# A change to a kernel

A Trainium2 kernel in raw Bass. Each change is traced through the code before it is run; then its result is given, and at the end why.

## The inputs

The reference program's inputs, by name, type and shape:

~~~text
L0_attn_hidden_states: float32 [2, 2048, 256]
L0_attn_wq: float32 [256, 1024]
L0_attn_wk: float32 [256, 1024]
L0_attn_wv: float32 [256, 1024]
L0_attn_wo: float32 [1024, 256]
L0_attn_rel_bias: float32 [32, 16]
L0_ffn_gate_w: float32 [8, 256]
L0_ffn_gate_b: float32 [8]
L0_ffn_expert_w: float32 [8, 256, 256]
L0_ffn_expert_b: float32 [8, 256]
~~~

## The kernel

This version passes the check below. Parts that the changes do not touch are left out, as marked.

~~~python
import numpy as np
import concourse.bass as bass
from concourse import mybir
from contextlib import ExitStack
B, S, D = 2, 2048, 256
H, DK = 16, 64
PAIRS = H // 2
NEG = -3.0e38
BUCKETS = 32
E = 8
KT = D // 128
TT = S // 128
QC = 512
CHUNKS = S // QC
QT = QC // 128
KC = S // 512
BAND = 3 * 128
EPS = 1e-5
# ... lines 19 to 25 left out
W_UNIT = 64.0
# ... lines 27 to 32 left out
def band_span(c, j):
    lo, hi = max(128 * (j - 1), QC * c), min(128 * (j + 2), QC * (c + 1))
    return (lo - QC * c, hi - QC * c, lo - 128 * (j - 1)) if lo < hi else None
# ... lines 36 to 43 left out
YJ = QT // 2
RING = 8
SLOTS = B * CHUNKS
FILLS = 3 * 4
# ... lines 48 to 53 stand in the diff
WO_AT = 15
INV_UNIT = 512.0
SQ = 16
def piece_plan(c):
# ... lines 58 to 71 left out
def jobs_of(g):
    out = []
    for s, (kind, n) in sorted(JOBS.items()):
        if kind == "proj":
            if g % CHUNKS == CHUNKS - 1:
                continue
# ... lines 78 to 83 stand in the diff
    hot = (np.arange(BUCKETS)[:, None] == bucket[None, :]).astype(np.float32)
    onehot = np.zeros((BUCKETS, 2, 512), np.float32)
    onehot[:, 0, :511] = hot[:, ::-1]
# ... lines 87 to 101 left out
def layer(nc, x, w_pairs, wo, rel_bias, gate_wT, gate_b, expert_wT, expert_bT, onehot, rows, eye, out, w_scratch, t_scratch):
# ... lines 103 to 105 left out
    with ctx:
# ... lines 107 to 110 left out
        def sem(name):
            return ctx.enter_context(nc.semaphore(name))
        xh = sb("xh", [128, KT, B * S], f16)
        xl = sb("xl", [128, KT, B * S], f16)
# ... lines 115 to 118 left out
        tab = sb("tab", [128, 2, 9, 128], f32)
# ... lines 120 to 122 left out
        acc = [sb(f"acc{n}", [128, 2, QC], f32) for n in range(2)]
# ... lines 124 to 139 left out
        ident = sb("ident", [128, 128], f32)
# ... lines 141 to 152 left out
        mv = sb("mv", [128, TT, 2], f32)
# ... lines 154 to 157 left out
        psums = sb("psums", [128, KT, TT // 4], f32)
        pooled = sb("pooled", [128, KT], f32)
        gwT = sb("gwT", [128, KT, E], f32)
        eb = sb("eb", [128, FF], f32)
        g1 = sb("g1", [1, 8, E], f32)
        gate = sb("gate", [128, E], f32)
        qh, ql, kh, kl = [[qk[:, S * (2 * n + b):S * (2 * n + b + 1)] for b in range(B)] for n in range(4)]
        xr = qk[:, :].bitcast(f32).rearrange("p (t d) -> p t d", d=D)
        twin = ew16[:, 0, 0, :].bitcast(f32).rearrange("p (h n) -> p h n", h=2)
        kd = ew16[:, 0, 1, :].rearrange("p (b n k) -> p b n k", b=B, n=2)
        ewh, ewl = ew16[:, 0, :, :], ew16[:, 1, :, :]
        pflat = prob[:, :, :, :].rearrange("p r h q -> p (r h q)")
        ewf = pflat[:, 0:KT * FF * 128].rearrange("p (k n) -> p k n", k=KT)
        ge = prob[:, :, :, :].rearrange("p r h q -> p (r h) q")
# ... lines 172 to 178 stand in the diff
        pm = pb("pm", [128, 512], f32)
        consts_in = sem("consts_in")
        rel_in = sem("rel_in")
# ... lines 182 to 188 left out
        xr_in = [sem(f"xr_in{b}") for b in range(B)]
        ew_in = sem("ew_in")
        ew_hi = sem("ew_hi")
        ew_lo = sem("ew_lo")
# ... lines 193 to 233 left out
        y_add = sem("y_add")
        y_zero = sem("y_zero")
        lnv = sem("lnv")
        ln_add = sem("ln_add")
        ln_sq = sem("ln_sq")
        xn_ready = sem("xn_ready")
        tr_ready = sem("tr_ready")
        xh_a = sem("xh_a")
        xl_v = sem("xl_v")
        res = sem("res")
        gv = sem("gv")
        g_log = sem("g_log")
# ... lines 246 to 257 stand in the diff
        def step_of(n):
            g, s = divmod(n % STEPS, TT)
            return g, s, key_tiles(g % CHUNKS)[s]
# ... lines 261 to 269 left out
        def _(sp):
# ... lines 271 to 298 left out
            def inverse_in(G):
                sp.wait_ge(den_row, G + 1)
                for h in range(2):
                    sp.dma_start(den_c[32 * h:32 * h + 32, :], den_s[64 * h:64 * h + 1, :].rearrange("o (a b) -> o a b", b=SQ)).then_inc(den_in, 16)
                sp.wait_ge(inv_hi, G + 1)
                sp.wait_ge(inv_lo, G + 1)
                sp.wait_ge(inv_ready, G + 1)
                for n in range(2):
                    for h in range(2):
                        sp.dma_start(inv_r[2 * n + h:2 * n + h + 1, :].rearrange("o (a b) -> o a b", b=SQ),
                                     inv16[32 * h:32 * h + 32, n, :]).then_inc(inv_in, 16)
            max_in(0, 0)
            with sp.Fori(0, PAIRS) as i:
# ... lines 312 to 318 left out
                sp.dma_start(t2f[:, :, :], t_scratch[1, bass.ds(2 * i + 2, 2), :, :].rearrange("h p u -> p h u")).then_inc(t2_in, 16)
                sp.wait_ge(wo_lo, i + 1)
                sp.dma_start(wo_s[:, :], wo[bass.ds(i * 128, 128), :]).then_inc(wo_in, 16)
# ... lines 322 to 348 stand in the diff
                nc.gpsimd.tensor_tensor(inv16[:, 1, :], inv_c[:, :], inv16[:, 0, :], ALU.subtract).then_inc(inv_lo, 1)
            with pool.Fori(0, PAIRS) as i:
                for n in range(STEPS):
                    g, s, _ = step_of(n)
# ... lines 353 to 362 left out
                    nc.gpsimd.tensor_tensor(acc[g % 2][:, :, :], a, prob[:, n % RING, :, :], ALU.add).then_inc(sum_p, 1)
                    if s == REST_AT:
                        rest_of_inverse(G)
            rest_of_inverse(G_ALL)
        @block.tensor
        def _(pe):
            def transposes(k):
                for g in range(GROUPS):
                    n = k * GROUPS + g
                    pe.wait_ge(xn_ready, n + 1)
                    if n >= 2:
                        pe.wait_ge(xh_a, KT * (n - 1))
                        pe.wait_ge(xl_v, KT * (n - 1))
# ... lines 376 to 382 stand in the diff
                    cols = slice(S * b + QC * (f % 4), S * b + QC * (f % 4) + QC)
                    terms = [(w[:, f // 4, k, :], t[:, k, cols]) for k in range(KT) for w, t in ((wh, xh), (wl, xh), (wh, xl))]
                    for n, (w, t) in enumerate(terms):
                        last = nc.tensor.matmul(bank, w, t, start=(n == 0), stop=(n == len(terms) - 1))
                else:
                    for t in range(4):
                        at = S * b + 128 * (4 * (f - 8) + t)
                        terms = [(t_[:, k, at:at + 128], w[:, 2, k, :]) for k in range(KT) for w, t_ in ((wh, xh), (wl, xh), (wh, xl))]
                        for n, (t_, w) in enumerate(terms):
                            last = nc.tensor.matmul(bank[:, 128 * t:128 * t + 128], t_, w, start=(n == 0), stop=(n == len(terms) - 1))
                last.then_inc(fill, 1)
# ... lines 394 to 405 left out
            def scores(n):
# ... lines 407 to 409 left out
                terms = [(kh[b][:, keys], qh[b][:, queries]), (kh[b][:, keys], ql[b][:, queries]),
# ... lines 411 to 416 left out
            def piece(G, g, u):
# ... lines 418 to 421 left out
                at = 128 * (QT * c + t)
                for h in range(2):
                    last = nc.tensor.matmul(pre[:, h, :], qh[b][64 * h:64 * h + 64, at:at + 128],
# ... lines 425 to 429 left out
            def values(i, n):
# ... lines 431 to 436 left out
                for h in range(2):
                    last = nc.tensor.matmul(po[64 * h:64 * h + 64, :], v[:, g // CHUNKS, j, 64 * h:64 * h + 64],
                                            prob[:, n % RING, h, :], start=(s == 0), stop=(s == TT - 1))
                last.then_inc(pv_done, 1)
            def denominators(G, g):
                pe.wait_ge(sum_p, (G + 1) * SUMS)
                for h in range(2):
                    last = nc.tensor.matmul(pm[64 * h:64 * h + 64, :], unit[:, :], acc[(g + 1) % 2][:, h, :], start=True, stop=True)
                last.then_inc(den_ready, 1)
# ... lines 446 to 452 stand in the diff
                        pe.wait_ge(wo_lo, loads)
                for n in range(2):
                    at = 128 * (2 * t + n)
# ... lines 456 to 462 stand in the diff
                G = i * SLOTS + g
                if kind == "den":
                    pe.wait_ge(den_row, G + 1)
                elif kind == "inv":
                    pe.wait_ge(o_lo, G + 1)
                elif kind == "y":
                    pe.wait_ge(y_add, G * YJ + n + 2)
                elif kind == "max":
                    pe.wait_ge(m_row, G + 2)
                elif n < 8:
# ... lines 473 to 552 left out
                    before = jobs(n + 1, before)
            pe.wait_ge(y_add, G_ALL * YJ + 1)
            denominators(G_ALL, 0)
            pe.wait_ge(den_row, G_ALL + 1)
# ... lines 557 to 566 stand in the diff
                if n:
                    pe.wait_ge(ft_out, n)
                for a in range(4):
                    for k in range(KT):
# ... lines 571 to 604 stand in the diff
                act.wait_ge(ln_add, k + 1)
                nc.scalar.activation(std[:, :], var[:, :], ACT.Sqrt).then_inc(ln_sq, 1)
            def high_tokens(k):
                for g in range(GROUPS):
                    act.wait_ge(tr_ready, k * GROUPS + g + 1)
                    for a in range(KT):
                        at = S * (k % B) + 512 * g
                        act.activation(xh[:, a, at:at + 512], st[:, 2 * (g % 2) + a, :], ACT.Copy,
                                       accum_out=psums[:, a, g:g + 1]).then_inc(xh_a, 1)
            def split_weights(k):
                act.wait_ge(w_in, 16 * (k + 1))
                nc.scalar.activation(wh[:, :, :, :], w3[:, :, :, :], ACT.Copy, scale=W_UNIT).then_inc(w_hi, 1)
            def high(b, f, bank, P):
# ... lines 618 to 628 left out
            def probs(i, n, bands):
                g, s, _ = step_of(n)
# ... lines 631 to 661 left out
            def high_output(G):
                act.wait_ge(o_norm, G + 1)
                act.wait_ge(y_ready, G * YJ + 1)
                nc.scalar.activation(o16[:, 0, :], pm[:, :], ACT.Copy).then_inc(o_hi, 1)
# ... lines 666 to 687 left out
            with act.Fori(0, PAIRS) as i:
                bands = 0
                def rest(n):
# ... lines 691 to 708 left out
                    for at, kind, k in jobs_of(g):
                        if at == s:
                            if kind == "den":
                                sums_of_psum(G)
                            if kind == "proj":
                                high(1 - g // CHUNKS, k, pm[:, :], i * B + g // CHUNKS + 1)
                            elif kind == "max":
                                max_row(G + 1)
                for n in range(0, STEPS, 2):
                    g, s, _ = step_of(n)
                    ahead, u = piece_at(s)
                    rise_of_piece(i * SLOTS + g + ahead, (g + ahead) % SLOTS, u)
                    for m in (n + 2, n + 3):
# ... lines 722 to 748 stand in the diff
                base = k * LN_STEPS
                for t in range(TT):
                    nc.vector.bn_stats(stats[:, t, :], src[:, TT * b + t, :]).then_inc(lnv, 1)
                dve.wait_ge(lnv, base + TT)
                for t in range(TT):
                    nc.vector.bn_aggr(mv[:, t, :], stats[:, t, :]).then_inc(lnv, 1)
                dve.wait_ge(lnv, base + 2 * TT)
                nc.vector.tensor_scalar(var[:, :], mv[:, :, 1], EPS, None, ALU.add).then_inc(ln_add, 1)
                dve.wait_ge(ln_sq, k + 1)
                nc.vector.reciprocal(rstd[:, :], std[:, :]).then_inc(lnv, 1)
                dve.wait_ge(lnv, base + 2 * TT + 1)
                nc.vector.tensor_tensor(newton[:, :], rstd[:, :], rstd[:, :], ALU.mult).then_inc(lnv, 1)
                dve.wait_ge(lnv, base + 2 * TT + 2)
                nc.vector.tensor_tensor(newton[:, :], newton[:, :], var[:, :], ALU.mult).then_inc(lnv, 1)
                dve.wait_ge(lnv, base + 2 * TT + 3)
                nc.vector.tensor_scalar(newton[:, :], newton[:, :], -0.5, 1.5, ALU.mult, ALU.add).then_inc(lnv, 1)
                dve.wait_ge(lnv, base + 2 * TT + 4)
                nc.vector.tensor_tensor(rstd[:, :], rstd[:, :], newton[:, :], ALU.mult).then_inc(lnv, 1)
                dve.wait_ge(lnv, base + 2 * TT + 5)
            def low_tokens(k, g):
                for a in range(KT):
                    n = (k * GROUPS + g) * KT + a
                    at = S * (k % B) + 512 * g
                    dve.wait_ge(xh_a, n + 1)
                    nc.vector.tensor_tensor(xl[:, a, at:at + 512], st[:, 2 * (g % 2) + a, :], xh[:, a, at:at + 512],
                                            ALU.subtract).then_inc(xl_v, 1)
            def normalise(k, ln, src, b):
                for g in range(GROUPS):
                    if k * GROUPS + g >= 2:
# ... lines 778 to 784 stand in the diff
                        low_tokens(k, g - 1)
                low_tokens(k, GROUPS - 1)
                dve.wait_ge(xn_ready, (k + 1) * GROUPS)
                nc.vector.memset(g1[0:1, 6, 0:1], 0.0).then_inc(lnv, 1)
                dve.wait_ge(lnv, ln * LN_STEPS + 2 * TT + 6)
                nc.vector.memset(g1[0:1, 6, 1:2], 0.0).then_inc(lnv, 1)
            def residual(ln, r, b):
                for t in range(TT):
                    a = TT * b + t
                    last = nc.vector.tensor_scalar(y[:, a, :], y[:, a, :], mv[:, t, 0:1], rstd[:, t:t + 1], ALU.subtract, ALU.mult)
                last.then_inc(lnv, 1)
                dve.wait_ge(lnv, ln * LN_STEPS + 2 * TT + 6)
                dve.wait_ge(xr_in[b], 16)
                for t in range(TT):
                    a = TT * b + t
                    nc.vector.tensor_tensor(xr[:, a, :], xr[:, a, :], y[:, a, :], ALU.add).then_inc(res, 1)
                dve.wait_ge(res, r * TT + TT)
                nc.vector.memset(g1[0:1, 6, 1:2], 0.0).then_inc(lnv, 1)
# ... lines 803 to 855 left out
            def band(i, n, bands):
# ... lines 857 to 859 left out
                lo, hi, at = span
# ... lines 861 to 863 left out
                o = st[:, 2 * (n % 2):2 * (n % 2) + 2, lo:hi]
                nc.vector.tensor_tensor(o, o, t1[:, :, at:at + hi - lo], ALU.add).then_inc(band_in, 1)
                return bands + 1
            def invert(G):
                dve.wait_ge(den_in, 32 * (G + 1))
                nc.vector.reciprocal(inv_c[:, :], den_c[:, :]).then_inc(den_inv, 1)
            def normalise_output(G):
                dve.wait_ge(inv_ready, G + 2)
                dve.wait_ge(o_out, G + 1)
                nc.vector.tensor_tensor(pm[:, :], o_raw[:, :], pm[:, :], ALU.mult).then_inc(o_norm, 1)
            def low_output(G):
                dve.wait_ge(o_hi, G + 1)
                nc.vector.tensor_tensor(o16[:, 1, :], pm[:, :], o16[:, 0, :], ALU.subtract).then_inc(o_lo, 1)
# ... lines 877 to 888 stand in the diff
            nc.vector.tensor_tensor(far[:, 2, :], far[:, 0, :], far[:, 1, :], ALU.subtract).then_inc(set_v, 1)
            dve.wait_ge(set_v, 2)
            nc.vector.tensor_copy(far16[:, :], far[:, 2, :]).then_inc(set_v, 1)
# ... lines 892 to 894 left out
            nc.vector.tensor_tensor(far[:, 4, :], far[:, 2, :], far[:, 3, :], ALU.subtract).then_inc(set_v, 1)
            dve.wait_ge(set_v, 5)
            nc.vector.tensor_scalar(far[:, 5, :], far[:, 3, :], rowc[:, 9:10], None, ALU.mult).then_inc(set_v, 1)
            dve.wait_ge(set_v, 6)
            for to, heads in ((0, H), (H, 2)):
                nc.vector.scalar_tensor_tensor(farv[:, 0, to:to + heads], far[:, 4, 0:heads], rowc[:, 10:11],
                                               far[:, 5, 0:heads], ALU.mult, ALU.add).then_inc(set_v, 1)
# ... lines 902 to 931 left out
            with dve.Fori(0, PAIRS) as i:
# ... lines 933 to 943 left out
                def rest(n):
                    g, s, _ = step_of(n)
# ... lines 946 to 952 left out
                    for at, kind, k in jobs_of(g):
                        if at == s:
                            if kind == "proj":
                                if k < 8:
                                    low(1 - g // CHUNKS, k, pm[:, :], i * B + g // CHUNKS + 1)
                            elif kind == "inv":
                                normalise_output(G)
                            elif kind == "y":
                                add_output(G, g, k)
                for n in range(0, STEPS, 2):
                    if n % TT == LOW_AT:
                        low_output(i * SLOTS + n // TT)
                    next_maximum(n)
                    bands = band(i, n + 2, bands)
                    next_maximum(n + 1)
# ... lines 968 to 989 stand in the diff
                nc.vector.tensor_copy(g1[0:1, 3, :], g1[0:1, 1, :]).then_inc(gv, 1)
                nc.vector.max(g1[0:1, 2, :], g1[0:1, 1, :]).then_inc(gv, 1)
                dve.wait_ge(gv, b * 11 + 5)
                nc.vector.tensor_scalar(g1[0:1, 4, 0:1], g1[0:1, 2, 0:1], -1.0, None, ALU.mult).then_inc(gv, 1)
                nc.vector.tensor_scalar(g1[0:1, 3, :], g1[0:1, 1, :], g1[0:1, 2, 1:2], None, ALU.is_ge).then_inc(gv, 1)
                dve.wait_ge(gv, b * 11 + 7)
                dve.wait_ge(g_exp, b + 1)
                nc.vector.tensor_tensor(g1[0:1, 5, :], g1[0:1, 5, :], g1[0:1, 3, :], ALU.mult).then_inc(gv, 1)
                dve.wait_ge(gv, b * 11 + 8)
                nc.vector.reduce_sum(g1[0:1, 4, 1:2], g1[0:1, 5, :], AX.X).then_inc(gv, 1)
                dve.wait_ge(gv, b * 11 + 9)
                nc.vector.reciprocal(g1[0:1, 4, 2:3], g1[0:1, 4, 1:2]).then_inc(gv, 1)
                dve.wait_ge(gv, b * 11 + 10)
                nc.vector.tensor_scalar(g1[0:1, 7, :], g1[0:1, 5, :], g1[0:1, 4, 2:3], None, ALU.mult).then_inc(gv, 1)
# ... lines 1004 to 1031 stand in the diff
    from concourse.bass_utils import run_bass_kernel_spmd
    c = np.ascontiguousarray
    onehot, rows, eye = shape_tables()
    ew, eb = np.asarray(L0_ffn_expert_w), np.asarray(L0_ffn_expert_b)
    w = np.stack([np.asarray(a).reshape(KT, 128, PAIRS, 128) for a in (L0_attn_wq, L0_attn_wk, L0_attn_wv)])
    w = w.transpose(3, 2, 0, 1, 4).reshape(PAIRS, 128, 3 * KT * 128)
    arrays = {
        "x": c(L0_attn_hidden_states), "w_pairs": c(np.concatenate([w, w[:1]])),
        "wo": c(L0_attn_wo), "rel_bias": c(L0_attn_rel_bias),
        "gate_wT": c(np.asarray(L0_ffn_gate_w).T), "gate_b": c(np.asarray(L0_ffn_gate_b).reshape(1, E)),
        "expert_wT": c(ew.reshape(E * D, D).T), "expert_bT": c(eb.reshape(FF, 128).T),
# ... lines 1043 to 1052 left out
~~~

## The check

Each version is built for the chip and then run in the instruction-level simulator with its race detector on. The run must end, and the outputs must be finite and agree with the reference within bounds. A version can fail by a data race, a semaphore race, a deadlock, NaN or inf, wrong values, a read of memory that it has not written, or a refusal by the build. The simulator fills memory that was never written with NaN and refuses most reads of bytes that still belong to an earlier tile. The race detector takes semaphore waits and drains, with what follows from them, as order. Queue order serves between TensorE's matmuls and transposes, except in the row-tile case below; on another engine it does not order a compute instruction's write after an earlier compute instruction's read, whatever the distance. It also counts as data races, when nothing orders them, two engines on one PSUM bank and 32-partition quadrant, reads included; two matmuls from different row tiles of one tiling mode into one bank and quadrant; and two Pool instructions in which different Q7 cores both read or both write the same 16 partitions, the cores being counted from each operand's start partition. A wait on an engine's compute instruction covers its earlier compute instructions. Most reads of SBUF or PSUM bytes last written under another tensor's name are refused, padding included.

## Change 1, to the kernel above

~~~diff
--- before.py
+++ after.py
@@ -48,6 +48,11 @@
 G_ALL = SLOTS * PAIRS
 FF = E * KT
 LN_STEPS = 2 * TT + 7
+LN_RES = [2, 4]
+LN_FF = [3, 5]
+LN_OUT, LN_LAST = 6, 7
+LN_OPS = 6
+GE = 16
 JOBS = {1: ("den", 0), 2: ("proj", 0), 4: ("proj", 1), 6: ("proj", 2), 8: ("inv", 0), 11: ("max", 0), 12: ("y", 0), 14: ("y", 1),
         15: ("proj", 3)}
 INV_AT, REST_AT, HIGH_AT, LOW_AT = 4, 6, 9, 10
@@ -78,6 +83,12 @@
             n += 4 * (g % CHUNKS)
         out.append((s, kind, n))
     return out
+def ln_call(k):
+    return TT if k < LN_LAST else TT // CHUNKS
+def ln_tiles(k):
+    return sum(ln_call(n) for n in range(B, k + 1))
+def at_unit(b, t, m):
+    return (b * CHUNKS + t) * FF + m
 def shape_tables():
     rp = np.arange(-255, 256)
     bucket = np.array([max(n for n in range(16) if BUCKET_FROM[n] <= abs(r)) + 16 * (r > 0) for r in rp])
@@ -172,7 +183,8 @@
         hot = pflat[0:BUCKETS, 0:1024].rearrange("p (n u) -> p n u", n=2)
         by_dist = pflat[0:H, 1024:2048].rearrange("p (n u) -> p n u", n=2)
         accf = acc
-        xn = [a[:, :, :].rearrange("p h q -> p (h q)") for a in acc]
+        xn = [v[:, b, :, :].rearrange("p (n t) d -> p n (t d)", n=2) for b in range(B)]
+        lnt = tab[:, :, :, :].rearrange("p h n u -> p (h n u)")
         st = pb("st", [128, 4, 512], f32)
         pre = pb("pre", [128, 2, 512], f32)
         po = pb("po", [128, 512], f32)
@@ -246,12 +258,20 @@
         g_exp = sem("g_exp")
         g_bc = sem("g_bc")
         gate_set = sem("gate_set")
+        e_stat = sem("e_stat")
+        e_aggr = sem("e_aggr")
+        e_inv = sem("e_inv")
+        yn_set = sem("yn_set")
         ff_ready = sem("ff_ready")
         gelu_done = sem("gelu_done")
         ff_acc = sem("ff_acc")
         ft_ready = sem("ft_ready")
         ft_out = sem("ft_out")
         out_done = sem("out_done")
+        def norm(k):
+            part = lnt[:, 13 * TT * (k - B):13 * TT * (k - B + 1)]
+            return (part[:, 0:6 * TT].rearrange("p (t n) -> p t n", n=6), part[:, 6 * TT:8 * TT].rearrange("p (t n) -> p t n", n=2),
+                    part[:, 8 * TT:13 * TT].rearrange("p (n t) -> p n t", t=TT))
         block = ctx.enter_context(nc.Block())
         NBAND = sum(band_span(c, j) is not None for c in range(CHUNKS) for j in range(TT)) * B
         GROUPS = TT // 4
@@ -322,27 +342,28 @@
                 for g in range(SLOTS):
                     inverse_in(i * SLOTS + g)
                     max_in(i * SLOTS + g + 1, (g + 1) % SLOTS)
-            inverse_in(G_ALL)
             sp.wait_ge(y_ready, YJ * G_ALL + 1)
             sp.wait_ge(exp_done, STEPS * PAIRS + 4)
             sp.wait_ge(pv_done, STEPS * PAIRS + RING)
             sp.wait_ge(sum_p, (G_ALL + 1) * SUMS)
             sp.wait_ge(m_in, 32 * (G_ALL + 1))
             sp.wait_ge(lo_v, 8 * (B * PAIRS + 1))
-            for b in range(B):
-                sp.dma_start(xr[:, TT * b:TT * b + TT, :], x[b, :, :].rearrange("(t p) d -> p t d", p=128)).then_inc(xr_in[b], 16)
-                if b == 0:
-                    sp.dma_start(ewf, expert_wT.rearrange("(k p) n -> p k n", p=128)).then_inc(ew_in, 16)
-            for b in range(B):
-                sp.wait_ge(res, (2 * b + 2) * TT)
-                sp.dma_start(out[b, :, :].rearrange("(t p) d -> p t d", p=128), xr[:, TT * b:TT * b + TT, :]).then_inc(out_done, 16)
-            sp.wait_ge(out_done, 16 * B)
+            sp.dma_start(xr[:, 0:TT, :], x[0, :, :].rearrange("(t p) d -> p t d", p=128)).then_inc(xr_in[0], 16)
+            sp.dma_start(ewf, expert_wT.rearrange("(k p) n -> p k n", p=128)).then_inc(ew_in, 16)
+            inverse_in(G_ALL)
+            sp.dma_start(xr[:, TT:2 * TT, :], x[1, :, :].rearrange("(t p) d -> p t d", p=128)).then_inc(xr_in[1], 16)
+            sp.wait_ge(res, 3 * GROUPS)
+            sp.dma_start(out[0, :, :].rearrange("(t p) d -> p t d", p=128), xr[:, 0:TT, :]).then_inc(out_done, 16)
+            for t in range(CHUNKS):
+                sp.wait_ge(res, 3 * GROUPS + t + 1)
+                sp.dma_start(out[1, QC * t:QC * t + QC, :].rearrange("(t p) d -> p t d", p=128),
+                             xr[:, TT + 4 * t:TT + 4 * t + 4, :]).then_inc(out_done, 16)
+            sp.wait_ge(out_done, 16 * (1 + CHUNKS))
         @block.gpsimd
         def _(pool):
             nc.gpsimd.memset(ones[:, :], 1.0).then_inc(set_pool, 1)
             nc.gpsimd.memset(unit[:, :], 1.0 / INV_UNIT).then_inc(set_pool, 1)
             nc.gpsimd.memset(wo16[:, :, :], 0.0).then_inc(wo_lo, 1)
-            pool.wait_ge(tr_ready, B * GROUPS)
             nc.gpsimd.memset(acc[1][:, :, :], 1.0).then_inc(sum_p, SUMS)
             def rest_of_inverse(G):
                 pool.wait_ge(inv_hi, G + 1)
@@ -376,7 +397,7 @@
                     for a in range(KT):
                         for t in range(4):
                             last = nc.tensor.transpose(st[:, 2 * (g % 2) + a, 128 * t:128 * t + 128],
-                                                       xn[g % 2][:, D * t + 128 * a:D * t + 128 * a + 128], ident[:, :])
+                                                       xn[k % B][:, g % 2, D * t + 128 * a:D * t + 128 * a + 128], ident[:, :])
                     last.then_inc(tr_ready, 1)
             def project(b, f, bank):
                 if f < 8:
@@ -446,7 +467,7 @@
             def inverses(G):
                 pe.wait_ge(inv_in, 64 * (G + 1))
                 nc.tensor.matmul(pm[:, :], sel[:, :], inv_r[:, :], start=True, stop=True).then_inc(inv_ready, 1)
-            def output(G, t, loads):
+            def output(G, t, loads, bank=pm):
                 if t == 0:
                     pe.wait_ge(o_lo, G + 1)
                     if loads is not None:
@@ -456,7 +477,7 @@
                     terms = [(o16[:, 0, at:at + 128], wo16[:, 0, :]), (o16[:, 0, at:at + 128], wo16[:, 1, :]),
                              (o16[:, 1, at:at + 128], wo16[:, 0, :])]
                     for r, (o, w) in enumerate(terms):
-                        last = nc.tensor.matmul(pm[:, D * n:D * n + D], o, w, start=(r == 0), stop=(r == len(terms) - 1))
+                        last = nc.tensor.matmul(bank[:, D * n:D * n + D], o, w, start=(r == 0), stop=(r == len(terms) - 1))
                 last.then_inc(y_ready, 1)
             def bank_left(i, g, job):
                 s, kind, n = job
@@ -557,10 +578,7 @@
             inverses(G_ALL)
             pe.wait_ge(o_lo, G_ALL + 1)
             for t in range(YJ):
-                if t:
-                    pe.wait_ge(y_add, G_ALL * YJ + t + 1)
-                output(G_ALL, t, None)
-            pe.wait_ge(y_add, (G_ALL + 1) * YJ + 1)
+                output(G_ALL, t, None, (pm, po)[t])
             def back(b, t):
                 n = b * CHUNKS + t
                 pe.wait_ge(ff_acc, (n + 1) * FF)
@@ -571,34 +589,55 @@
                         last = nc.tensor.transpose(pre[:, a // 2, D * (a % 2) + 128 * k:D * (a % 2) + 128 * k + 128],
                                                    accf[t % 2][:, k, 128 * a:128 * a + 128], ident[:, :])
                 last.then_inc(ft_ready, 1)
-            for b in range(B):
-                if b:
-                    pe.wait_ge(gelu_done, CHUNKS * FF * b)
-                transposes(B + b)
+            def spare_transposes(k, g):
+                pe.wait_ge(xn_ready, k * GROUPS + g + 1)
+                pe.wait_ge(xh_a, KT * (k * GROUPS + g))
+                pe.wait_ge(xl_v, KT * (k * GROUPS + g))
+                for a in range(KT):
+                    for t in range(4):
+                        last = nc.tensor.transpose((po, pm)[a][:, 128 * t:128 * t + 128],
+                                                   xn[k % B][:, g % 2, D * t + 128 * a:D * t + 128 * a + 128], ident[:, :])
+                last.then_inc(tr_ready, 1)
+            def gate_log(b):
                 pe.wait_ge(gv, b * 11 + 2)
                 for k in range(KT):
                     last = nc.tensor.matmul(pm[0:1, 0:E], pooled[:, k:k + 1], gwT[:, k, :], start=(k == 0), stop=(k == KT - 1))
                 last.then_inc(g_log, 1)
+            def gate_rows(b):
                 pe.wait_ge(gv, b * 11 + 11)
                 nc.tensor.matmul(pm[:, 0:E], ones[0:1, :], g1[0:1, 7, :], start=True, stop=True).then_inc(g_bc, 1)
-                pe.wait_ge(ew_hi, 1)
-                pe.wait_ge(ew_lo, 1)
-                pe.wait_ge(xh_a, (B + b + 1) * KT * GROUPS)
-                pe.wait_ge(xl_v, (B + b + 1) * KT * GROUPS)
+            def expert(b, t, m):
+                n = at_unit(b, t, m)
+                if n >= 4:
+                    pe.wait_ge(gelu_done, n - 3)
+                elif n % 2 == 0:
+                    pe.wait_ge(xh_a, KT * (B * GROUPS + 3 + n // 2))
+                    pe.wait_ge(xl_v, KT * (B * GROUPS + 3 + n // 2))
+                cols = slice(S * b + QC * t, S * b + QC * t + QC)
+                terms = [(w[:, k, 128 * m:128 * m + 128], a[:, k, cols]) for k in range(KT) for w, a in ((ewh, xh), (ewl, xh), (ewh, xl))]
+                for r, (w, a) in enumerate(terms):
+                    last = nc.tensor.matmul(st[:, n % 4, :], w, a, start=(r == 0), stop=(r == len(terms) - 1))
+                last.then_inc(ff_ready, 1)
+            transposes(B)
+            pe.wait_ge(ew_hi, 1)
+            pe.wait_ge(ew_lo, 1)
+            for b in range(B):
                 for t in range(CHUNKS):
+                    pe.wait_ge(xh_a, KT * ((B + b) * GROUPS + t + 1))
+                    pe.wait_ge(xl_v, KT * ((B + b) * GROUPS + t + 1))
                     for m in range(FF):
-                        n = (b * CHUNKS + t) * FF + m
-                        if n >= 4:
-                            pe.wait_ge(gelu_done, n - 3)
-                        cols = slice(S * b + QC * t, S * b + QC * t + QC)
-                        terms = [(w[:, k, 128 * m:128 * m + 128], a[:, k, cols]) for k in range(KT)
-                                 for w, a in ((ewh, xh), (ewl, xh), (ewh, xl))]
-                        for r, (w, a) in enumerate(terms):
-                            last = nc.tensor.matmul(st[:, n % 4, :], w, a, start=(r == 0), stop=(r == len(terms) - 1))
-                        last.then_inc(ff_ready, 1)
-                    if t:
-                        back(b, t - 1)
-                back(b, CHUNKS - 1)
+                        expert(b, t, m)
+                        if (t, m) == (0, 11):
+                            gate_log(b)
+                        if (t, m) == (0, 15):
+                            gate_rows(b)
+                        if m == 5 and b * CHUNKS + t:
+                            back(b - (t == 0), (t - 1) % CHUNKS)
+                        if b == 0 and t == CHUNKS - 1 and m % 4 == 2:
+                            if m == 2:
+                                pe.wait_ge(gate_set, 1)
+                            spare_transposes(B + 1, m // 4)
+            back(B - 1, CHUNKS - 1)
         @block.scalar
         def _(act):
             def ln_sqrt(k):
@@ -722,27 +761,80 @@
                         bands = probs(i, m, bands)
                     rest(n)
                     rest(n + 1)
+            def norm_sqrt(k):
+                act.wait_ge(ln_add, k + 1)
+                _, _, rows_k = norm(k)
+                nc.scalar.activation(rows_k[:, 1, 0:ln_call(k)], rows_k[:, 0, 0:ln_call(k)], ACT.Sqrt).then_inc(ln_sq, 1)
+            def norm_tile(k, n, to, src):
+                _, _, rows_k = norm(k)
+                return nc.scalar.activation(to, src, ACT.Identity, bias=rows_k[:, 4, n:n + 1], scale=rows_k[:, 2, n:n + 1])
+            def norm_in_place(k, b, first, tiles):
+                act.wait_ge(e_inv, LN_OPS * (k - B + 1))
+                for n in tiles:
+                    last = norm_tile(k, n - first, y[:, TT * b + n, :], y[:, TT * b + n, :])
+                return last
+            def norm_tokens(k, b, g):
+                act.wait_ge(e_inv, LN_OPS * (LN_FF[b] - B + 1))
+                act.wait_ge(tr_ready, k * GROUPS + max(g - 1, 0))
+                for t in range(4):
+                    last = norm_tile(LN_FF[b], 4 * g + t, xn[b][:, g % 2, D * t:D * t + D], xr[:, TT * b + 4 * g + t, :])
+                last.then_inc(xn_ready, 1)
+            def high_spare(k, g):
+                act.wait_ge(tr_ready, k * GROUPS + g + 1)
+                act.wait_ge(gv, 2)
+                for a in range(KT):
+                    at = S * (k % B) + 512 * g
+                    act.activation(xh[:, a, at:at + 512], (po, pm)[a][:, :], ACT.Copy, accum_out=psums[:, a, g:g + 1]).then_inc(xh_a, 1)
+            norm_sqrt(LN_RES[0])
             sums_of_psum(G_ALL)
+            for g in range(GROUPS):
+                norm_in_place(LN_RES[0], 0, 0, range(4 * g, 4 * g + 4)).then_inc(yn_set, 1)
             high_inverse(G_ALL)
-            high_output(G_ALL)
             act.wait_ge(ew_in, 16)
             nc.scalar.activation(ewh, ewf, ACT.Copy, scale=W_UNIT).then_inc(ew_hi, 1)
+            norm_sqrt(LN_FF[0])
+            high_output(G_ALL)
+            high_tokens(B)
+            norm_sqrt(LN_RES[1])
+            act.wait_ge(ew_lo, 1)
             for b in range(B):
-                ln_sqrt(B + 3 * b)
-                ln_sqrt(B + 3 * b + 1)
-                high_tokens(B + b)
-                act.wait_ge(gv, b * 11 + 6)
-                nc.scalar.activation(g1[0:1, 5, :], g1[0:1, 1, :], ACT.Exp, bias=g1[0:1, 4, 0:1]).then_inc(g_exp, 1)
-                if b == 0:
-                    act.wait_ge(ew_lo, 1)
-                for m in range(CHUNKS * FF):
-                    n = b * CHUNKS * FF + m
-                    act.wait_ge(ff_ready, n + 1)
-                    if n >= 8:
-                        act.wait_ge(ff_acc, n - 7)
-                    nc.scalar.activation(ge[:, n % 8, :], st[:, n % 4, :], ACT.Gelu, bias=eb[:, m % FF:m % FF + 1],
-                                         scale=1.0 / W_UNIT).then_inc(gelu_done, 1)
-                ln_sqrt(B + 3 * b + 2)
+                for t in range(CHUNKS):
+                    for m in range(FF):
+                        n = at_unit(b, t, m)
+                        if (b, t, m) == (0, 0, 0):
+                            for g in range(GROUPS):
+                                norm_in_place(LN_RES[1], 1, 0, range(4 * g, 4 * g + 4)).then_inc(yn_set, 1)
+                        if (t, m) == (0, 14):
+                            act.wait_ge(gv, b * 11 + 6)
+                            nc.scalar.activation(g1[0:1, 5, :], g1[0:1, 1, :], ACT.Exp, bias=g1[0:1, 4, 0:1]).then_inc(g_exp, 1)
+                        if (b, t, m) == (0, 2, 2):
+                            norm_sqrt(LN_FF[1])
+                        if (b, t) == (0, 2) and m in (8, 11):
+                            norm_tokens(B + 1, 1, m // 9)
+                        if (b, t) == (0, 3):
+                            if m % 4 == 3:
+                                high_spare(B + 1, m // 4)
+                            if m in (4, 8):
+                                norm_tokens(B + 1, 1, 2 + m // 8)
+                        if (b, t, m) == (1, 1, 0):
+                            norm_sqrt(LN_OUT)
+                        if (b, t) == (1, 1) and m in (6, 8, 10, 12):
+                            g = (m - 6) // 2
+                            norm_in_place(LN_OUT, 0, 0, range(4 * g, 4 * g + 4)).then_inc(yn_set, 1)
+                        if b == 1 and t >= 1:
+                            c = t - 1
+                            if m == 11:
+                                norm_sqrt(LN_LAST + c)
+                            if m == 14:
+                                norm_in_place(LN_LAST + c, 1, 4 * c, range(4 * c, 4 * c + 4)).then_inc(yn_set, 1)
+                        act.wait_ge(ff_ready, n + 1)
+                        if n >= GE:
+                            act.wait_ge(ff_acc, n - GE + 1)
+                        nc.scalar.activation(ge[:, n % GE, :], st[:, n % 4, :], ACT.Gelu, bias=eb[:, m:m + 1],
+                                             scale=1.0 / W_UNIT).then_inc(gelu_done, 1)
+            c = CHUNKS - 1
+            norm_sqrt(LN_LAST + c)
+            norm_in_place(LN_LAST + c, 1, 4 * c, range(4 * c, 4 * c + 4)).then_inc(yn_set, 1)
         @block.vector
         def _(dve):
             def statistics(k, src, b):
@@ -778,7 +870,7 @@
                         dve.wait_ge(tr_ready, k * GROUPS + g - 1)
                     for t in range(4):
                         a = 4 * g + t
-                        last = nc.vector.tensor_scalar(xn[g % 2][:, D * t:D * t + D], src[:, TT * b + a, :], mv[:, a, 0:1],
+                        last = nc.vector.tensor_scalar(xn[b][:, g % 2, D * t:D * t + D], src[:, TT * b + a, :], mv[:, a, 0:1],
                                                        rstd[:, a:a + 1], ALU.subtract, ALU.mult)
                     last.then_inc(xn_ready, 1)
                     if g:
@@ -877,12 +969,12 @@
             def low_wo(k):
                 dve.wait_ge(wo_hi, k + 1)
                 nc.vector.scalar_tensor_tensor(wo16[:, 1, :], wo_s[:, :], W_UNIT, wo16[:, 0, :], ALU.mult, ALU.subtract).then_inc(wo_lo, 1)
-            def add_output(G, g, t):
+            def add_output(G, g, t, bank=pm):
                 at = ((g - 1) % SLOTS) * QT + 2 * t
                 dve.wait_ge(y_ready, G * YJ + t + 2)
                 dve.wait_ge(y_zero, 1)
                 to = y[:, at:at + 2, :].rearrange("p a d -> p (a d)")
-                nc.vector.scalar_tensor_tensor(to, pm[:, :], 1.0 / W_UNIT, to, ALU.mult, ALU.add).then_inc(y_add, 1)
+                nc.vector.scalar_tensor_tensor(to, bank[:, :], 1.0 / W_UNIT, to, ALU.mult, ALU.add).then_inc(y_add, 1)
             dve.wait_ge(rel_in, 64)
             dve.wait_ge(consts_in, 16 * 6)
             nc.vector.tensor_tensor(rb[:, 2, :], rb[:, 0, :], rb[:, 1, :], ALU.subtract).then_inc(set_v, 1)
@@ -968,22 +1060,62 @@
                     bands = band(i, n + 3, bands)
                     rest(n)
                     rest(n + 1)
-            invert(G_ALL)
-            normalise_output(G_ALL)
-            low_output(G_ALL)
-            for t in range(YJ):
-                add_output(G_ALL, 0, t)
-            dve.wait_ge(ew_hi, 1)
-            nc.vector.scalar_tensor_tensor(ewl, ewf, W_UNIT, ewh, ALU.mult, ALU.subtract).then_inc(ew_lo, 1)
-            dve.wait_ge(y_add, (G_ALL + 1) * YJ + 1)
-            for b in range(B):
-                statistics(B + 3 * b, y, b)
-                residual(B + 3 * b, 2 * b, b)
-                statistics(B + 3 * b + 1, xr, b)
-                normalise(B + b, B + 3 * b + 1, xr, b)
+            def tile_sums(k, n, src):
+                sums, _, _ = norm(k)
+                nc.vector.bn_stats(sums[:, n, :], src).then_inc(e_stat, 1)
+            def variances(k):
+                sums, means, rows_k = norm(k)
+                dve.wait_ge(e_stat, ln_tiles(k))
+                for n in range(ln_call(k)):
+                    nc.vector.bn_aggr(means[:, n, :], sums[:, n, :]).then_inc(e_aggr, 1)
+                dve.wait_ge(e_aggr, ln_tiles(k))
+                nc.vector.tensor_scalar(rows_k[:, 0, 0:ln_call(k)], means[:, 0:ln_call(k), 1], EPS, None, ALU.add).then_inc(ln_add, 1)
+            def deviations(k):
+                _, means, rows_k = norm(k)
+                var_k, std_k, inv_k, step_k, less_k = [rows_k[:, n, 0:ln_call(k)] for n in range(5)]
+                base = LN_OPS * (k - B)
+                dve.wait_ge(ln_sq, k + 1)
+                nc.vector.reciprocal(inv_k, std_k).then_inc(e_inv, 1)
+                dve.wait_ge(e_inv, base + 1)
+                nc.vector.tensor_tensor(step_k, inv_k, inv_k, ALU.mult).then_inc(e_inv, 1)
+                dve.wait_ge(e_inv, base + 2)
+                nc.vector.tensor_tensor(step_k, step_k, var_k, ALU.mult).then_inc(e_inv, 1)
+                dve.wait_ge(e_inv, base + 3)
+                nc.vector.tensor_scalar(step_k, step_k, -0.5, 1.5, ALU.mult, ALU.add).then_inc(e_inv, 1)
+                dve.wait_ge(e_inv, base + 4)
+                nc.vector.tensor_tensor(inv_k, inv_k, step_k, ALU.mult).then_inc(e_inv, 1)
+                dve.wait_ge(e_inv, base + 5)
+                nc.vector.scalar_tensor_tensor(less_k, means[:, 0:ln_call(k), 0], -1.0, inv_k, ALU.mult, ALU.mult).then_inc(e_inv, 1)
+            def add_rows(b, g, done):
+                at = TT * b + 4 * g
+                dve.wait_ge(yn_set, done)
+                to = xr[:, at:at + 4, :].rearrange("p t d -> p (t d)")
+                nc.vector.tensor_tensor(to, to, y[:, at:at + 4, :].rearrange("p t d -> p (t d)"), ALU.add).then_inc(res, 1)
+            def add_and_sum(b, g):
+                add_rows(b, g, b * GROUPS + g + 1)
+                dve.wait_ge(res, b * GROUPS + g + 1)
+                for t in range(4):
+                    tile_sums(LN_FF[b], 4 * g + t, xr[:, TT * b + 4 * g + t, :])
+            def tokens(b, g):
+                _, means, rows_k = norm(LN_FF[b])
+                k = B + b
+                if g >= 2:
+                    dve.wait_ge(tr_ready, k * GROUPS + g - 1)
+                for t in range(4):
+                    n = 4 * g + t
+                    last = nc.vector.tensor_scalar(xn[b][:, g % 2, D * t:D * t + D], xr[:, TT * b + n, :], means[:, n, 0:1],
+                                                   rows_k[:, 2, n:n + 1], ALU.subtract, ALU.mult)
+                last.then_inc(xn_ready, 1)
+            def low_spare(k, g):
+                for a in range(KT):
+                    at = S * (k % B) + 512 * g
+                    dve.wait_ge(xh_a, (k * GROUPS + g) * KT + a + 1)
+                    nc.vector.tensor_tensor(xl[:, a, at:at + 512], (po, pm)[a][:, :], xh[:, a, at:at + 512], ALU.subtract).then_inc(xl_v, 1)
+            def pool_tokens(b):
                 dve.wait_ge(xh_a, (B + b + 1) * KT * GROUPS)
                 for k in range(KT):
                     nc.vector.reduce_sum(pooled[:, k:k + 1], psums[:, k, :], AX.X).then_inc(gv, 1)
+            def gate_of(b):
                 dve.wait_ge(g_log, b + 1)
                 nc.vector.scalar_tensor_tensor(g1[0:1, 1, :], pm[0:1, 0:E], 1.0 / S, g1[0:1, 0, :], ALU.mult, ALU.add).then_inc(gv, 1)
                 dve.wait_ge(gv, b * 11 + 3)
@@ -1004,28 +1136,98 @@
                 dve.wait_ge(g_bc, b + 1)
                 nc.vector.tensor_copy(gate[:, :], pm[:, 0:E]).then_inc(gate_set, 1)
                 dve.wait_ge(gate_set, b + 1)
-                def ft_copy(t):
-                    dve.wait_ge(ft_ready, b * CHUNKS + t + 1)
-                    nc.vector.tensor_copy(y[:, TT * b + 4 * t:TT * b + 4 * t + 4, :].rearrange("p a d -> p (a d)"),
-                                          pre[:, :, :].rearrange("p a n -> p (a n)")).then_inc(ft_out, 1)
-                for m in range(CHUNKS * FF):
-                    t, e, o = m // FF, m // KT % E, m % KT
-                    n = b * CHUNKS * FF + m
-                    dve.wait_ge(gelu_done, n + 1)
-                    if e:
-                        dve.wait_ge(ff_acc, n - KT + 1)
-                        nc.vector.scalar_tensor_tensor(accf[t % 2][:, o, :], ge[:, n % 8, :], gate[:, e:e + 1], accf[t % 2][:, o, :],
-                                                       ALU.mult, ALU.add).then_inc(ff_acc, 1)
+            def expert_sum(b, t, m):
+                e, o, n = m // KT, m % KT, at_unit(b, t, m)
+                dve.wait_ge(gelu_done, n + 1)
+                if e:
+                    dve.wait_ge(ff_acc, n - KT + 1)
+                    nc.vector.scalar_tensor_tensor(accf[t % 2][:, o, :], ge[:, n % GE, :], gate[:, e:e + 1], accf[t % 2][:, o, :],
+                                                   ALU.mult, ALU.add).then_inc(ff_acc, 1)
+                else:
+                    if b * CHUNKS + t >= 2:
+                        dve.wait_ge(ft_ready, b * CHUNKS + t - 1)
+                    nc.vector.tensor_scalar(accf[t % 2][:, o, :], ge[:, n % GE, :], gate[:, e:e + 1], None, ALU.mult).then_inc(ff_acc, 1)
+            def ft_copy(b, t):
+                dve.wait_ge(ft_ready, b * CHUNKS + t + 1)
+                nc.vector.tensor_copy(y[:, TT * b + 4 * t:TT * b + 4 * t + 4, :].rearrange("p a d -> p (a d)"),
+                                      pre[:, :, :].rearrange("p a n -> p (a n)")).then_inc(ft_out, 1)
+            def chunk_sums(b, c):
+                dve.wait_ge(ft_out, b * CHUNKS + c + 1)
+                for t in range(4):
+                    if b:
+                        tile_sums(LN_LAST + c, t, y[:, TT + 4 * c + t, :])
                     else:
-                        if b * CHUNKS + t >= 2:
-                            dve.wait_ge(ft_ready, b * CHUNKS + t - 1)
-                        nc.vector.tensor_scalar(accf[t % 2][:, o, :], ge[:, n % 8, :], gate[:, e:e + 1], None, ALU.mult).then_inc(ff_acc, 1)
-                    if t and m % FF == FF - 1:
-                        ft_copy(t - 1)
-                ft_copy(CHUNKS - 1)
-                dve.wait_ge(ft_out, b * CHUNKS + CHUNKS)
-                statistics(B + 3 * b + 2, y, b)
-                residual(B + 3 * b + 2, 2 * b + 1, b)
+                        tile_sums(LN_OUT, 4 * c + t, y[:, 4 * c + t, :])
+            for n in range(TT):
+                tile_sums(LN_RES[0], n, y[:, n, :])
+            variances(LN_RES[0])
+            deviations(LN_RES[0])
+            invert(G_ALL)
+            dve.wait_ge(xr_in[0], 16)
+            for g in range(GROUPS):
+                add_and_sum(0, g)
+            variances(LN_FF[0])
+            normalise_output(G_ALL)
+            deviations(LN_FF[0])
+            low_output(G_ALL)
+            for g in range(GROUPS):
+                tokens(0, g)
+                if g:
+                    low_tokens(B, g - 1)
+                if g == 1:
+                    dve.wait_ge(ew_hi, 1)
+                    nc.vector.scalar_tensor_tensor(ewl, ewf, W_UNIT, ewh, ALU.mult, ALU.subtract).then_inc(ew_lo, 1)
+            low_tokens(B, GROUPS - 1)
+            for t in range(YJ):
+                add_output(G_ALL, 0, t, (pm, po)[t])
+            dve.wait_ge(y_add, (G_ALL + 1) * YJ + 1)
+            pool_tokens(0)
+            for n in range(TT):
+                tile_sums(LN_RES[1], n, y[:, TT + n, :])
+            variances(LN_RES[1])
+            deviations(LN_RES[1])
+            gate_of(0)
+            dve.wait_ge(xr_in[1], 16)
+            for b in range(B):
+                for t in range(CHUNKS):
+                    for m in range(FF):
+                        if (b, t, m) == (1, 0, 0):
+                            pool_tokens(1)
+                            gate_of(1)
+                        expert_sum(b, t, m)
+                        if m == 6 and b * CHUNKS + t:
+                            ft_copy(b - (t == 0), (t - 1) % CHUNKS)
+                        if (b, t) == (0, 1) and m in (4, 7, 10, 13):
+                            add_and_sum(1, (m - 4) // 3)
+                        if (b, t, m) == (0, 1, 15):
+                            variances(LN_FF[1])
+                        if (b, t, m) == (0, 2, 3):
+                            deviations(LN_FF[1])
+                        if (b, t) == (0, 3) and m % 4 == 3:
+                            low_spare(B + 1, m // 4)
+                        if (b, t) == (1, 0) and 8 <= m < 12:
+                            chunk_sums(0, m - 8)
+                        if (b, t, m) == (1, 0, 12):
+                            variances(LN_OUT)
+                        if (b, t, m) == (1, 1, 2):
+                            deviations(LN_OUT)
+                        if (b, t) == (1, 1) and m in (8, 10, 12, 14):
+                            add_rows(0, (m - 8) // 2, 2 * GROUPS + (m - 8) // 2 + 1)
+                        if b == 1 and t >= 1:
+                            if m == 7:
+                                chunk_sums(1, t - 1)
+                            if m == 9:
+                                variances(LN_LAST + t - 1)
+                            if m == 12:
+                                deviations(LN_LAST + t - 1)
+                            if m == 15:
+                                add_rows(1, t - 1, 3 * GROUPS + t)
+            c = CHUNKS - 1
+            ft_copy(B - 1, c)
+            chunk_sums(1, c)
+            variances(LN_LAST + c)
+            deviations(LN_LAST + c)
+            add_rows(1, c, 3 * GROUPS + c + 1)
 def kernel(L0_attn_hidden_states, L0_attn_wq, L0_attn_wk, L0_attn_wv, L0_attn_wo, L0_attn_rel_bias,
            L0_ffn_gate_w, L0_ffn_gate_b, L0_ffn_expert_w, L0_ffn_expert_b):
     import concourse.bacc as bacc
~~~

### Trace

1. Hunks in order.
 - Constants: LN_RES, LN_FF, LN_OUT, LN_LAST, LN_OPS and GE=16; helpers ln_call, ln_tiles, at_unit.
 - `xn` moves from acc to v; `lnt` is a view of tab; new e_stat, e_aggr, e_inv, yn_set; `norm(k)` slices lnt.
 - SP: `inverse_in(G_ALL)` moves behind the batch 0 xr and ewf loads; output leaves in five DMAs. Pool loses its tr_ready wait.
 - PE: the last `output` uses pm and po; spare_transposes, gate_log, gate_rows and expert are interleaved.
 - ACT: norms as Identity, high_spare, gelu ring of 16.
 - DVE: the tail is rewritten in interleaved form.

2. Space in tab. It has 2·9·128 = 2304 fp32 columns. Calls k=2..10 take nine parts of 13·16 = 208, ending at 1872. Sums fill 0..95, means 96..127, five rows 128..207. This fits.

3. Does `xn` in v match? v[:, b] is TT·128 = 2048 columns, split by n=2 into 1024, which is 4·D. ewf shows prob to be fp32, and v is multiplied with prob, so fp32 is consistent. In the prologue batch 1's tokens no longer share a buffer with batch 0's. Projected v values follow `fill`, and PE issues transposes before it; a wait on fill covers them. In the tail, DVE's tokens(0) follow the ln_sq wait, which covers ACT's earlier v writes. ACT reaches norm_tokens(…,1,…) after many ff_ready waits, covering PE's last reads of v[:,1].

4. Pool's lost wait guarded acc[1] as a transpose source. acc is no longer that source, so the wait has nothing left to protect.

5. e_inv reaches 6, 12, 18, 24, 30 after calls 2 to 6.

6. First tail section, cycles? DVE: stats(2), needs ACT norm_sqrt(2), which is ACT's first tail item. Then invert needs den_in, from SP after den_row, from ACT sums_of_psum. add_and_sum(0,g) needs yn_set 1..4 and xr_in[0]. ACT high_inverse needs den_inv, already issued. ACT norm_sqrt(3) needs variances(3), placed before normalise_output. high_output follows o_norm; low_output gives o_lo; PE writes pm and po. No cycle.

7. The last output. pm is free once o_lo is reached; po was copied before o_out. add_output(1) waits G·YJ+3 = 131 and reads po. gate_log waits gv 2, incremented by pool_tokens(0) behind the y_add wait, so pm is free of readers. It adds y tiles 28..31, while the early tile_sums read y 0..15, so the new overlap does not touch the same bytes.

8. Is the y read at `tile_sums(LN_RES[0], n, …)` ordered after the loop's adds? Tiles 12..15 were written at g=4 of the last pair. PE waits on y_add in its y jobs and DVE later waits on y_ready, so the chain closes. The VectorE page of the Trainium skill says a same-engine read after write needs a semaphore; this chain supplies it.

9. st banks at expert. n=0 waits xh_a and xl_v ≥ 2·11 = 22, i.e. group 2 out of banks 0,1; n=2 waits 24, group 3 out of banks 2,3. n≥4 waits gelu_done n-3. Sound.

10. Gelu ring. GE·512 = 8192 columns = all of prob. ewf overlaps slots 0..7; ACT waits ew_lo before any gelu. Slots 8..15 were last read by PE and Pool; PE waited sum_p (G_ALL+1)·SUMS in denominators, and ACT waits ff_ready. Reuse at n=16 waits ff_acc 1.

11. Gate deadlock? b=0: DVE stands in gate_of until g_log, after expert 11, which needs gelu 8. Exp precedes gelu 14; gate_rows follows expert 15, needing gelu 12. All free. b=1: DVE stops at n=64; expert 75 needs gelu 72, whose ring wait is ff_acc 56. Gelu 79 needs ff_acc 64, available. back(0,3) at m=5 needs ff_acc 64, available.

12. Spare transposes. k=3. norm_tokens g=0,1 wait tr_ready 12; g=2 at (0,3,4) waits 13, made by PE at m=2; g=3 at m=8 waits 14, made at m=6. Spare 1 waits xh_a and xl_v 26, made by high_spare(0) and low_spare(0) at m=3. gate_set 1 frees pm. psums reuse waits gv 2. ACT reads pm while DVE reads po: different banks.

13. yn_set and res. yn_set: 4, 8, 12, then 13..16; the LN_OUT normalisations at m=6..12 precede LAST 0 at m=14. add_rows waits 2·4+g+1 and 3·4+t. res: 4, 8, 12, 13..16; SP waits 12 and 13..16. Batch 0's add at m=14 comes before m=15, so the orders agree.

14. Chunk pipeline at (1,t≥1): back m=5, ft_copy m=6, sums m=7, variances m=9, sqrt m=11, deviations m=12, in place m=14, add m=15. ACT's m=11 needs DVE past sum 9, with gelu 10 done. No cycle. accf reuse waits ft_ready n-1.

15. SP's earlier load of xr[0] into qk. The den_row wait no longer precedes it, which formerly covered every PE loop instruction. Remaining waits: y_ready 129, exp_done +4, pv_done, sum_p, m_in, lo_v. A PE `piece` issued after the last `values` would be uncovered; the order is in left-out lines, so nothing shown makes it a fault.

16. tab as workspace. The first tile_sums writes lnt columns 0..5 with no wait after `rest(n + 1)`. A reader of tab in next_maximum or on another engine must be covered by a wait already passed. The readers of tab are left out, so this stays open but unproved.

17. Forecast: every printed count and handoff closes. The riskiest accesses are the reuse of tab right after the loop, and the early xr load, held by `sp.wait_ge(exp_done, STEPS * PAIRS + 4)` and its neighbours. A pass is expected; if it fails, a data race on tab or qk would be the first fault.

Verdict before the run: it passes the check (chance of passing: 69 in 100).

### Result

The version passed the check. It also gave the right result on a Trainium2 chip.

## Why change 1 passed

A near version failed with a data race:

~~~text
PsumBankConflict: PSUM bank conflict (core 0): PE WRITE(st) and the earlier Activation READ(st) both use PSUM bank 0, partitions 0-31, and nothing orders them: the earlier instruction is Activation instruction #1877 and engine PE is only synchronized with Activation instructions through #1876.
Prior Instruction I-8031 : ACT Activation wait:S[tr_ready]>=11 out=[dt.float16@xh_set+1024:[[8192, 128], [1, 512]], dt.float32@psums_set+2:[[8, 128], [1, 1]]] in=[dt.float32@st_set:[[2048, 128], [1, 512]], 0, 1, 0] func=ActivationFunctionType.Copy  update:S[xh_a]++1
[cut]
~~~

From that version to this one:

~~~diff
--- before.py
+++ after.py
@@ -611,4 +611,7 @@
                 if n >= 4:
                     pe.wait_ge(gelu_done, n - 3)
+                elif n % 2 == 0:
+                    pe.wait_ge(xh_a, KT * (B * GROUPS + 3 + n // 2))
+                    pe.wait_ge(xl_v, KT * (B * GROUPS + 3 + n // 2))
                 cols = slice(S * b + QC * t, S * b + QC * t + QC)
                 terms = [(w[:, k, 128 * m:128 * m + 128], a[:, k, cols]) for k in range(KT) for w, a in ((ewh, xh), (ewl, xh), (ewh, xl))]
~~~

The tightest place is where `expert` takes the four `st` banks over from the last token transposes. Groups 2 and 3 of `transposes(B)` fill banks 0 to 3. ACT reads them in `high_tokens(B)` and DVE reads them in `low_tokens`. Units 0 to 3 have no `gelu_done` wait, and the chunk wait at t=0 asks only for 2·(8+1) = 18, which does not reach group 2.

The near version lacked the `elif` branch. Its message names the ACT read with `tr_ready` ≥ 11, which is group 2, a=0, in bank 0: increment 21 of `xh_a`. The strongest earlier PE wait on `xh_a`, in the last `transposes` group, asks for 2·(11−1) = 20. This fits the message: Activation is covered through #1876 and the read is #1877.

The added lines ask for 2·11 = 22 on `xh_a` and `xl_v` before unit 0, which clears banks 0 and 1, and for 2·12 = 24 before unit 2, which clears banks 2 and 3. Units 1 and 3 follow on the same queue. The deciding rule is in the message and in the Trainium skill's PSUM page: two engines on one bank and quadrant must be ordered, reads included.

The trace in hindsight. Step 9 decided it: 22 before unit 0 and 24 before unit 2, both of which recount correctly. Steps 15 and 16 left two doubts open on left-out lines: the early `xr` load into `qk`, and the reuse of `tab` by `tile_sums`. The pass settles both for the simulator's race detector. The correct chip result agrees but proves no order there. Step 7's claim that `po` was copied before `o_out` also rested on lines that are not printed. Step 9 did not set its 22 against the weaker waits of 18 and 20 already on PE, which is what makes the branch necessary.

To carry over. When matmuls move up to start right behind transposes that used the same PSUM banks, compute for each bank the count its last reader on every engine reaches, and compare it with the strongest wait the TensorE queue has already passed.
